# Moving the partition-shifted sign copies of the later chunks from VectorE to GpSimd in the first convolution phase

A Trainium2 kernel in raw Bass, reviewed for correctness before it was run.

## The reference

~~~python
import numpy as np
import jax
import jax.numpy as jnp
def _softmax(x, axis=-1):
    return jax.nn.softmax(x, axis=axis)
def _gelu(x):
    return jax.nn.gelu(x, approximate=True)
def _silu(x):
    return jax.nn.silu(x)
def _sigmoid(x):
    return jax.nn.sigmoid(x)
def _layernorm(x, axis=-1, eps=1e-5):
    m = jnp.mean(x, axis=axis, keepdims=True)
    v = jnp.var(x, axis=axis, keepdims=True)
    return (x - m) / jnp.sqrt(v + eps)
def _scatter_add(tgt, idx, src, axis=0):
    return tgt.at[idx].add(src)
def _segment_sum(src, seg, n):
    return jax.ops.segment_sum(src, seg, n)
kernel_name = 'mk_conv_preact_d4_conv_nhwc32_db3b4f'
def setup_inputs(seed: int = 0):
    np.random.seed(seed)
    _w = jnp.asarray
    def _rec_inputs():
        import jax
        import jax.numpy as jnp
        _gk = jax.random.key(seed)
        x = -0.0001636 + 1 * jax.random.normal(jax.random.fold_in(_gk, 1), (16, 224, 224, 32), jnp.float32)
        return x
    x = _rec_inputs()
    def _L0_conv_setup():
        import jax, jax.numpy as jnp
        import numpy as np
        MAX_OFFSET = 28
        key = jax.random.key(seed)
        k1, k2, k3 = jax.random.split(key, 3)
        B, H, Wd, C = (64, 224, 224, 32)
        x = jax.random.normal(k1, (B, H, Wd, C), dtype=jnp.float32)
        W = jax.random.normal(k2, (C, 2), dtype=jnp.float32)
        b = jax.random.normal(k3, (2,), dtype=jnp.float32)
        return {'x': x, 'W': W, 'b': b, 'y': 224}
    _L0_conv_all = _L0_conv_setup()
    _L0_conv_in = {k: v for k, v in _L0_conv_all.items() if k in ('W', 'b', )}
    del _L0_conv_all
    def _L1_conv_setup():
        import jax, jax.numpy as jnp
        from jax import lax
        import numpy as np
        @jax.custom_vjp
        def ste_sign(x):
            return jnp.where(x >= 0, 1.0, -1.0).astype(x.dtype)
        def _ste_fwd(x):
            return (ste_sign(x), x)
        def _ste_bwd(x, g):
            return (g * (jnp.abs(x) <= 1.0).astype(g.dtype),)
        ste_sign.defvjp(_ste_fwd, _ste_bwd)
        key = jax.random.key(seed)
        k1, k2 = jax.random.split(key)
        B, H, Wd, Cin = (16, 256, 256, 32)
        M, kh, kw, Cout = (4, 3, 3, 32)
        x = jax.random.normal(k1, (B, H, Wd, Cin), dtype=jnp.float32)
        W = jax.random.normal(k2, (M, kh, kw, Cin, Cout), dtype=jnp.float32)
        b = jnp.zeros((M, Cout), dtype=jnp.float32)
        return {'x': x, 'W': W, 'b': b}
    _L1_conv_all = _L1_conv_setup()
    _L1_conv_in = {k: v for k, v in _L1_conv_all.items() if k in ('W', 'b', )}
    del _L1_conv_all
    def _L2_conv_setup():
        import jax, jax.numpy as jnp
        import numpy as np
        KX = 32
        KY = 32
        def dct_matrix(N):
            n = jnp.arange(N, dtype=jnp.float32)
            k = n[:, None]
            D = jnp.cos(jnp.pi * (n[None, :] + 0.5) * k / N)
            scale = jnp.where(jnp.arange(N) == 0, jnp.sqrt(1.0 / N), jnp.sqrt(2.0 / N))
            return (D * scale[:, None]).astype(jnp.float32)
        key = jax.random.key(seed)
        ks = jax.random.split(key, 5)
        B, nX, nY, dv = (16, 256, 256, 32)
        x = jax.random.normal(ks[0], (B, nX, nY, dv), dtype=jnp.float32)
        R_real = jax.random.uniform(ks[1], (KX, KY, dv, dv), dtype=jnp.float32)
        R_imag = jax.random.uniform(ks[2], (KX, KY, dv, dv), dtype=jnp.float32)
        W = jax.random.normal(ks[3], (dv, dv), dtype=jnp.float32) * (1.0 / np.sqrt(dv))
        b = jax.random.normal(ks[4], (dv,), dtype=jnp.float32) * 0.05
        return {'x': x, 'R_real': R_real, 'R_imag': R_imag, 'W': W, 'b': b}
    _L2_conv_all = _L2_conv_setup()
    _L2_conv_in = {k: v for k, v in _L2_conv_all.items() if k in ('R_real', 'R_imag', 'W', 'b', )}
    del _L2_conv_all
    def _L3_conv_setup():
        import jax, jax.numpy as jnp
        import numpy as np
        KX = 32
        KY = 32
        def dct_matrix(N):
            n = jnp.arange(N, dtype=jnp.float32)
            k = n[:, None]
            D = jnp.cos(jnp.pi * (n[None, :] + 0.5) * k / N)
            scale = jnp.where(jnp.arange(N) == 0, jnp.sqrt(1.0 / N), jnp.sqrt(2.0 / N))
            return (D * scale[:, None]).astype(jnp.float32)
        key = jax.random.key(seed)
        ks = jax.random.split(key, 5)
        B, nX, nY, dv = (16, 256, 256, 32)
        x = jax.random.normal(ks[0], (B, nX, nY, dv), dtype=jnp.float32)
        R_real = jax.random.uniform(ks[1], (KX, KY, dv, dv), dtype=jnp.float32)
        R_imag = jax.random.uniform(ks[2], (KX, KY, dv, dv), dtype=jnp.float32)
        W = jax.random.normal(ks[3], (dv, dv), dtype=jnp.float32) * (1.0 / np.sqrt(dv))
        b = jax.random.normal(ks[4], (dv,), dtype=jnp.float32) * 0.05
        return {'x': x, 'R_real': R_real, 'R_imag': R_imag, 'W': W, 'b': b}
    _L3_conv_all = _L3_conv_setup()
    _L3_conv_in = {k: v for k, v in _L3_conv_all.items() if k in ('R_real', 'R_imag', 'W', 'b', )}
    del _L3_conv_all
    return {
        "x": x,
        "L0_conv_W": _L0_conv_in["W"],
        "L0_conv_b": _L0_conv_in["b"],
        "L1_conv_W": _L1_conv_in["W"],
        "L1_conv_b": _L1_conv_in["b"],
        "L2_conv_R_real": _L2_conv_in["R_real"],
        "L2_conv_R_imag": _L2_conv_in["R_imag"],
        "L2_conv_W": _L2_conv_in["W"],
        "L2_conv_b": _L2_conv_in["b"],
        "L3_conv_R_real": _L3_conv_in["R_real"],
        "L3_conv_R_imag": _L3_conv_in["R_imag"],
        "L3_conv_W": _L3_conv_in["W"],
        "L3_conv_b": _L3_conv_in["b"],
    }
def reference(x, L0_conv_W, L0_conv_b, L1_conv_W, L1_conv_b, L2_conv_R_real, L2_conv_R_imag, L2_conv_W, L2_conv_b, L3_conv_R_real, L3_conv_R_imag, L3_conv_W, L3_conv_b):
    import jax
    import jax.numpy as jnp
    def _L0_conv_ref(x, W, b, y):
        import jax, jax.numpy as jnp
        import numpy as np
        MAX_OFFSET = 28
        B, H, Wd, C = x.shape
        mean_feat = jnp.mean(x, axis=(1, 2))
        offsets = mean_feat @ W + b
        offsets = jnp.clip(offsets, 0, MAX_OFFSET).astype(jnp.int32)
        dy, dx = (offsets[:, 0], offsets[:, 1])
        idx = jnp.arange(y)
        src_i = idx[None, :] - dy[:, None]
        src_j = idx[None, :] - dx[:, None]
        vi = (src_i >= 0) & (src_i < H)
        vj = (src_j >= 0) & (src_j < Wd)
        ci = jnp.clip(src_i, 0, H - 1)
        cj = jnp.clip(src_j, 0, Wd - 1)
        bidx = jnp.arange(B)[:, None, None]
        gathered = x[bidx, ci[:, :, None], cj[:, None, :], :]
        mask = (vi[:, :, None] & vj[:, None, :])[..., None]
        return jnp.where(mask, gathered, jnp.zeros((), x.dtype))
    def _L1_conv_ref(x, W, b):
        import jax, jax.numpy as jnp
        from jax import lax
        import numpy as np
        @jax.custom_vjp
        def ste_sign(x):
            return jnp.where(x >= 0, 1.0, -1.0).astype(x.dtype)
        def _ste_fwd(x):
            return (ste_sign(x), x)
        def _ste_bwd(x, g):
            return (g * (jnp.abs(x) <= 1.0).astype(g.dtype),)
        ste_sign.defvjp(_ste_fwd, _ste_bwd)
        xq = ste_sign(x)
        wq = ste_sign(W)
        w_sum = wq.sum(axis=0)
        y = lax.conv_general_dilated(xq, w_sum, window_strides=(1, 1), padding='SAME', dimension_numbers=('NHWC', 'HWIO', 'NHWC'))
        return y + b.sum(axis=0)
    def _L2_conv_ref(x, R_real, R_imag, W, b):
        import jax, jax.numpy as jnp
        import numpy as np
        KX = 32
        KY = 32
        def dct_matrix(N):
            n = jnp.arange(N, dtype=jnp.float32)
            k = n[:, None]
            D = jnp.cos(jnp.pi * (n[None, :] + 0.5) * k / N)
            scale = jnp.where(jnp.arange(N) == 0, jnp.sqrt(1.0 / N), jnp.sqrt(2.0 / N))
            return (D * scale[:, None]).astype(jnp.float32)
        B, nX, nY, dv = x.shape
        R = R_real + 1j * R_imag
        D = dct_matrix(nY)
        v = jnp.moveaxis(x, -1, -3)
        v = jnp.einsum('kn,bcxn->bcxk', D, v)
        v = jnp.fft.rfft(v, axis=-2, norm='ortho')
        vt = v[..., :KX, :KY]
        vt = jnp.einsum('ijab,ejab->eiab', R, vt)
        nXf = nX // 2 + 1
        spec = jnp.zeros((B, dv, nXf, nY), dtype=vt.dtype).at[..., :KX, :KY].set(vt)
        u = jnp.fft.irfft(spec, n=nX, axis=-2, norm='ortho')
        u = jnp.einsum('kn,bcxk->bcxn', D, u)
        v_out = jnp.moveaxis(u, -3, -1)
        w = x @ W.T + b
        return jax.nn.relu(v_out + w)
    def _L3_conv_ref(x, R_real, R_imag, W, b):
        import jax, jax.numpy as jnp
        import numpy as np
        KX = 32
        KY = 32
        def dct_matrix(N):
            n = jnp.arange(N, dtype=jnp.float32)
            k = n[:, None]
            D = jnp.cos(jnp.pi * (n[None, :] + 0.5) * k / N)
            scale = jnp.where(jnp.arange(N) == 0, jnp.sqrt(1.0 / N), jnp.sqrt(2.0 / N))
            return (D * scale[:, None]).astype(jnp.float32)
        B, nX, nY, dv = x.shape
        R = R_real + 1j * R_imag
        D = dct_matrix(nY)
        v = jnp.moveaxis(x, -1, -3)
        v = jnp.einsum('kn,bcxn->bcxk', D, v)
        v = jnp.fft.rfft(v, axis=-2, norm='ortho')
        vt = v[..., :KX, :KY]
        vt = jnp.einsum('ijab,ejab->eiab', R, vt)
        nXf = nX // 2 + 1
        spec = jnp.zeros((B, dv, nXf, nY), dtype=vt.dtype).at[..., :KX, :KY].set(vt)
        u = jnp.fft.irfft(spec, n=nX, axis=-2, norm='ortho')
        u = jnp.einsum('kn,bcxk->bcxn', D, u)
        v_out = jnp.moveaxis(u, -3, -1)
        w = x @ W.T + b
        return jax.nn.relu(v_out + w)
    def _gn(v, G=16, eps=1e-5):
        B_, H_, W_, C_ = v.shape
        g = v.reshape(B_, H_, W_, G, C_ // G)
        m = jnp.mean(g, axis=(1, 2, 4), keepdims=True)
        s = jnp.var(g, axis=(1, 2, 4), keepdims=True)
        return ((g - m) / jnp.sqrt(s + eps)).reshape(v.shape)
    def _ln_c(v, eps=1e-6):
        m = jnp.mean(v, axis=-1, keepdims=True)
        s = jnp.var(v, axis=-1, keepdims=True)
        return (v - m) / jnp.sqrt(s + eps)
    def _ln_t(v, eps=1e-5):
        m = jnp.mean(v, axis=-1, keepdims=True)
        s = jnp.var(v, axis=-1, keepdims=True)
        return (v - m) / jnp.sqrt(s + eps)
    def _to_tokens(v):
        B_, H_, W_, C_ = v.shape
        return v.reshape(B_, H_ * W_, C_)
    def _from_tokens(t, like):
        return t.reshape(like.shape)
    x = x + _L0_conv_ref(_gn(x), L0_conv_W, L0_conv_b, 224)
    x = x + _L1_conv_ref(_gn(x), L1_conv_W, L1_conv_b)
    x = x + _L2_conv_ref(_gn(x), L2_conv_R_real, L2_conv_R_imag, L2_conv_W, L2_conv_b)
    x = x + _L3_conv_ref(_gn(x), L3_conv_R_real, L3_conv_R_imag, L3_conv_W, L3_conv_b)
    return x
_drawn_inputs = setup_inputs
def setup_inputs(seed=0):
    import zlib
    import numpy as np
    out = dict(_drawn_inputs(seed))
    spreads = {'L1_conv_b': (0.0, 0.8)}
    factors = {'L2_conv_R_real': 7.011,
     'L2_conv_R_imag': 7.058,
     'L2_conv_W': 3.229,
     'L2_conv_b': 64.0,
     'L3_conv_R_real': 7.056,
     'L3_conv_R_imag': 7.104,
     'L3_conv_W': 3.208,
     'L3_conv_b': 64.0}
    for name, (base, spread) in spreads.items():
        noise = np.random.default_rng([zlib.crc32(name.encode()), seed]).standard_normal(out[name].shape)
        drawn = base * np.exp(spread * noise) if base else spread * noise
        out[name] = jnp.asarray(drawn.astype(out[name].dtype))
    for name, factor in factors.items():
        out[name] = (out[name] * factor).astype(out[name].dtype)
    return out
~~~

## The kernel before

This version passed the check below.

Parts that the change does not touch are left out, as marked.

~~~python
import concourse.bass as bass
from concourse import mybir
from contextlib import ExitStack
import numpy as np
f32 = mybir.dt.float32
bf16 = mybir.dt.bfloat16
i32 = mybir.dt.int32
ALU = mybir.AluOpType
ACT = mybir.ActivationFunctionType
AX = mybir.AxisListType
SIZE = 224
C = 32
P = 128
HR = SIZE // 2
QG = P // C
NBLK = SIZE // QG
BANK = 512
MODES = 32
KP = 2 * MODES
MAXOFF = 28
EPS = 1e-5
NPIX = SIZE * SIZE // QG
RP = SIZE + 4
CMB = MAXOFF // QG
SECOND = NBLK - 32
SKIP = 32 - SECOND
def constants():
# ... lines 28 to 33 left out
    fwd = fwd.reshape(KP, 2, HR).transpose(2, 1, 0)
    dct = np.cos(np.pi * (r[None, :] + 0.5) * n[:, None] / SIZE)
    dct *= np.where(n == 0, root, np.sqrt(2.0 / SIZE))[:, None]
    dctf = dct.reshape(MODES, 7, 2, 16).transpose(1, 3, 2, 0).reshape(HR, 2, MODES)
    inv = (wave * np.where(n == 0, 1.0, 2.0)[:, None]).reshape(KP, SIZE)
    invs = np.zeros((KP, 2, QG, 32))
    for t in range(2):
# ... lines 41 to 56 left out
    ch = p % C
    pair = (ch[:, None] // 2 == ch[None, :] // 2) / (2.0 * QG)
    same = (ch[:, None] == ch[None, :]) / float(QG)
    out = {
        "k_fwd": fwd, "k_dctf": dctf, "k_dcti": np.tile(dct, (4, 1)),
        "k_invs": np.tile(invs.reshape(KP, 2, P), (2, 1, 1)), "k_rowf": rows.reshape(P, 2, KP),
        "k_colf": cols.reshape(P, 4, KP),
        "k_ident": np.eye(P), "k_pair": pair, "k_pairn": pair / NPIX, "k_same": same,
        "k_rows": np.tile(np.arange(MAXOFF), (P, 1)), "k_cols": QG * np.arange(CMB)[None, :] + (p // C)[:, None],
# ... lines 66 to 69 left out
class Semaphores:
    def __init__(self, nc):
        self.nc, self.made = nc, []
    def new(self, name):
        self.made.append(self.nc.alloc_semaphore(name))
# ... lines 75 to 77 left out
    def __exit__(self, *failed):
        if failed[0] is None:
            self.nc.clear_and_free_semaphores(self.made)
            self.nc.all_engine_barrier()
def load_constants(nc, sb, tag, names):
    out = {}
    with Semaphores(nc) as sems, nc.Block() as block:
        const_loaded = sems.new(tag + "const_loaded")
        for key, (src, shape) in names.items():
# ... lines 87 to 95 left out
def shift_conv_forward(nc, NB, x, w1, b1, w0, b0, con, statm, xpad, x2s, spec):
    ctx = ExitStack()
    with Semaphores(nc) as sems, ctx:
        def sb(name, shape, dt=f32):
            return ctx.enter_context(nc.sbuf_tensor("A_" + name, shape, dt))
        def sem(name):
            return sems.new("A_" + name)
        STEPS = 7
        SLOTS = STEPS + 2
        V = 4 * STEPS
        RING = 4
        OUTS = 4
        TW = 32 * C
        CHJ = 14
        STEPN = 8 * SIZE
        image = [sb(f"image{i}", [P, NBLK, SIZE]) for i in range(2)]
        signa = sb("signa", [P, NBLK * RP], bf16)
        signb = sb("signb", [P, NBLK * RP], bf16)
        tin = [sb(f"tin{i}", [HR, TW]) for i in range(RING)]
        tout = [sb(f"tout{i}", [HR, 2, BANK]) for i in range(OUTS)]
# ... lines 116 to 138 left out
        wsum = early[:, 36 * C:45 * C].rearrange("p (t c) -> p t c", c=C)
        zrow = early[0:29, 48 * C:48 * C + BANK]
        wtap = early[:, 64 * C:68 * C].rearrange("p (g c) -> p g c", c=C)
        braw = early[0:4, 70 * C:74 * C].rearrange("p (g c) -> p g c", c=C)
        cwa = sb("cwa", [P, 3, 2 * C], bf16)
        cwb = sb("cwb", [P, 3, 2 * C], bf16)
        w0s = sb("w0s", [C, 2])
        b0s = sb("b0s", [P, 2])
        ones = sb("ones", [P, P])
        mones = sb("mones", [P, 1])
        bias = sb("bias", [P, 1])
        epst = sb("epst", [P, 1])
        def three(t):
            return t[:, :].rearrange("p (j r) -> p j r", r=RP)
        sa, sbb = three(signa), three(signb)
        sps = [ctx.enter_context(nc.psum_tensor(f"A_sps{i}", [P, BANK], f32)) for i in range(2)]
        cps = [ctx.enter_context(nc.psum_tensor(f"A_cps{i}", [P, BANK], f32)) for i in range(2)]
        aps = [ctx.enter_context(nc.psum_tensor(f"A_aps{i}", [P, BANK], f32)) for i in range(2)]
        vps = ctx.enter_context(nc.psum_tensor("A_vps", [P, BANK], f32))
        mps = ctx.enter_context(nc.psum_tensor("A_mps", [P, BANK], f32))
        in_full = [sem(f"in_full{i}") for i in range(RING)]
        pad_done = sem("pad_done")
        off_ready = sem("off_ready")
        off_seen = sem("off_seen")
        off_taken = sem("off_taken")
        shift_full = sem("shift_full")
        shift_added = sem("shift_added")
        a_full = sem("a_full")
        a_copied = sem("a_copied")
        fix_ready = sem("fix_ready")
        fix_step = sem("fix_step")
        fixed = sem("fixed")
        sign_full = sem("sign_full")
        conv_full = sem("conv_full")
        conv_added = sem("conv_added")
        tout_read = sem("tout_read")
        rowspec_full = sem("rowspec_full")
        col_read = sem("col_read")
        spec_full = sem("spec_full")
        spec_sb = sem("spec_sb")
        spec_stored = sem("spec_stored")
        stored = [sem(f"stored{i}") for i in range(OUTS)]
        mean_in = sem("mean_in")
        mean_out = sem("mean_out")
        var_in = sem("var_in")
        var_out = sem("var_out")
        nk_ready = sem("nk_ready")
        sq_done = sem("sq_done")
        step = sem("step")
        wload = sem("wload")
        setup = sem("setup")
        block = ctx.enter_context(nc.Block())
        x_pix = x.rearrange("b r q c -> (b r q) c")
        pad_pix = xpad.rearrange("r q c -> (r q) c")
        uses = [len(range(i, 2 * STEPS, OUTS)) for i in range(OUTS)]
        def ring_base(b):
            if isinstance(b, int):
                return {-1: V, 0: 2 * V}.get(b, 48 + 64 * b if b < NB - 1 else 48 + 64 * (NB - 2) + 36)
            return 48 + 64 * b
        def ring_o(b, v):
            if isinstance(b, int) and b >= NB - 2:
                return v + 8 if v >= 4 else v + 4
            first = 4 if isinstance(b, int) and b == 0 else 0
            return (8 * (v // 4) + v % 4 + 4 if v >= 4 else 4 + v) - first - (4 if first and v >= 4 else 0)
        def ring_x(b, v):
            if isinstance(b, int) and b == -1:
                return v
# ... lines 206 to 210 left out
        def _(sp):
# ... lines 212 to 254 left out
            def body(b, has_x, has_tail):
                sp.wait_ge(off_ready, b + 2)
                sp.sem_inc(off_seen, 1)
                dy = sp.value_load(offi[0:1, 0:1], min_val=0, max_val=MAXOFF)
                dx = sp.value_load(offi[0:1, 1:2], min_val=0, max_val=MAXOFF)
                back = dy * SIZE + dx
                sp.sem_inc(off_taken, 1)
                t = 0
                for s in range(1, SLOTS):
# ... lines 264 to 277 left out
            body(1, True, True)
            with sp.Fori(1, NB // 2 - 1) as i:
                body(2 * i, True, True)
                body(2 * i + 1, True, True)
# ... lines 282 to 286 left out
        def _(pe):
# ... lines 288 to 323 left out
            def conv(b, n):
                j0 = 2 * n
                chunk = max(0, -(-(j0 + 1 - (CHJ - 2)) // CHJ))
                pe.wait_ge(sign_full, 4 * b + min(chunk, 3) + 1)
                pe.wait_ge(conv_added, V * b + n + 1)
                for tap in range(3):
                    for g, (src, wts) in enumerate(((sa, cwa), (sbb, cwb))):
                        last = nc.tensor.matmul(cps[n % 2][64 * g:64 * g + 64, 0:2 * SIZE], wts[:, tap, :],
                                                src[:, j0:j0 + 2, 1 + tap:1 + tap + SIZE],
# ... lines 333 to 375 left out
            def spectrum(b, k0, base):
                for k in range(k0, k0 + 4):
                    turn_spec(b, k, base + ring_t(b, k) if base is not None else None)
                    if k > k0:
                        forward_cols(b, k - 1, base + ring_t(b, k - 1))
# ... lines 381 to 414 left out
            body(1, 1, True, True, True, True)
            with pe.Fori(1, NB // 2 - 1) as i:
                body(2 * i, 0, True, True, True, True)
                body(2 * i + 1, 1, True, True, True, True)
# ... lines 419 to 423 left out
        def _(act):
            for i in range(OUTS):
                act.sem_inc(stored[i], 16)
            def copy_x(par, v, seq):
                p, half, j0 = step_of(v)
# ... lines 429 to 497 left out
            body(1, 1, True, True, True, True)
            with act.Fori(1, NB // 2 - 1) as i:
                body(2 * i, 0, True, True, True, True)
                body(2 * i + 1, 1, True, True, True, True)
# ... lines 502 to 509 left out
        def _(dve):
            at = {"base": 0, "n": 0}
            def link(ins):
                at["n"] += 1
                ins.then_inc(step, 1)
                dve.wait_ge(step, at["base"] + at["n"])
            dve.sem_inc(shift_added, 2)
            dve.sem_inc(conv_added, 2)
            nc.vector.memset(zrow, 0.0).then_inc(setup, 1)
            dve.wait_ge(wload, 16 * 7)
            link(nc.vector.tensor_scalar(wraw, wraw, 0.0, None, ALU.is_ge))
            link(nc.vector.tensor_tensor(wraw[:, 0:2], wraw[:, 0:2], wraw[:, 2:4], ALU.add))
            link(nc.vector.tensor_tensor(wsum, wraw[:, 0], wraw[:, 1], ALU.add))
# ... lines 523 to 546 left out
            def statistics(b, i, par):
                if i == 0:
                    link(nc.vector.bn_aggr(mv[:], stat[:, :, :].rearrange("p n s -> p (n s)")))
                    dve.sem_inc(mean_in, 1)
                    return
                if i <= 3:
                    dve.wait_ge(mean_out, 4 * (b + 1) + 1 + i)
                if i == 1:
                    link(nc.vector.tensor_copy(sm[:, 0:2], mps[:, 2:4]))
                    link(nc.vector.tensor_tensor(sm[:, 10:11], mv[:, 0:1], sm[:, 0:1], ALU.subtract))
                    link(nc.vector.scalar_tensor_tensor(out=sm[:, 2:3], in0=sm[:, 10:11], scalar=sm[:, 10:11], in1=mv[:, 1:2],
                                                        op0=ALU.mult, op1=ALU.add))
                    dve.sem_inc(mean_in, 1)
                if i == 2:
                    link(nc.vector.tensor_copy(sm[:, 3:4], mps[:, 4:5]))
                    dve.sem_inc(var_in, 1)
                    dve.wait_ge(var_out, b + 2)
                    link(nc.vector.reciprocal(lin[par][:, 0:1], sm[:, 4:5]))
                    link(nc.vector.scalar_tensor_tensor(out=lin[par][:, 1:2], in0=sm[:, 0:1], scalar=-1.0,
                                                        in1=lin[par][:, 0:1], op0=ALU.mult, op1=ALU.mult))
                    link(nc.vector.scalar_tensor_tensor(out=sm[:, 11:12], in0=sm[:, 1:2], scalar=sm[:, 0:1],
                                                        in1=lin[par][:, 0:1], op0=ALU.subtract, op1=ALU.mult))
                    link(nc.vector.tensor_scalar(wsc[:], w0s[:], sm[0:C, 11:12], None, ALU.mult))
                    dve.sem_inc(mean_in, 1)
                if i == 3:
                    link(nc.vector.tensor_tensor(sm[:, 12:14], mps[:, 6:8], b0s[:], ALU.add))
# ... lines 573 to 579 left out
                    link(nc.vector.tensor_copy(offi[:], sm[:, 18:20]))
                    dve.sem_inc(off_ready, 1)
                    nc.vector.tensor_scalar(rmask[par][:], con["k_rows"][:], sm[:, 18:19], None, ALU.is_ge)
                    nc.vector.tensor_tensor(cbias[par][:], bias[:], lin[par][:, 1:2], ALU.add)
                    link(nc.vector.tensor_scalar(cmask[par][:], con["k_cols"][:], sm[:, 19:20], None, ALU.is_ge))
                    nc.vector.tensor_scalar(rowfix[par][:], rmask[par][:], -1.0, lin[par][:, 1:2], ALU.add, ALU.mult)
                    nc.vector.tensor_scalar(colfix[par][:], cmask[par][:], -1.0, lin[par][:, 1:2], ALU.add,
                                            ALU.mult).then_inc(fix_ready, 1)
            def add_shifted(b, par, v):
                p, half, j0 = step_of(v)
                t = sps[v % 2][:, 0:4 * HR].rearrange("p (j r) -> p j r", r=HR)
                dve.wait_ge(shift_full, V * (b + 1) + v + 1)
                if v in (0, 12):
                    dve.wait_ge(fixed, 2 * (b + 1) + (1 if v == 0 else 2))
                if half == 0:
                    link(nc.vector.tensor_tensor(t[:, :, 0:MAXOFF], t[:, :, 0:MAXOFF],
                                                 rmask[par][:, None, :].to_broadcast([P, 4, MAXOFF]), ALU.mult))
                nb = min(4, CMB - j0)
                if nb > 0:
                    link(nc.vector.tensor_tensor(t[:, 0:nb, :], t[:, 0:nb, :],
                                                 cmask[par][:, j0:j0 + nb, None].to_broadcast([P, nb, HR]), ALU.mult))
                dst = image[par][:, j0:j0 + 4, half * HR:(half + 1) * HR]
                nc.vector.scalar_tensor_tensor(out=dst, in0=t[:, :, :], scalar=lin[par][:, 0:1], in1=dst, op0=ALU.mult,
                                               op1=ALU.add, accum_out=addsum[:, v:v + 1]).then_inc(shift_added, 1)
            def add_conv(b, par, n):
                dve.wait_ge(conv_full, V * b + n + 1)
                dst = image[par][:, 2 * n:2 * n + 2, :]
                nc.vector.scalar_tensor_tensor(out=dst, in0=cps[n % 2][:, 0:2 * SIZE].rearrange("p (j r) -> p j r", r=SIZE),
                                               scalar=cbias[par][:], in1=dst, op0=ALU.add, op1=ALU.add,
                                               accum_out=convsum[:, n:n + 1]).then_inc(conv_added, 1)
            def center(b, par):
                dve.wait_ge(shift_added, V * (b + 2) + 2)
                link(nc.vector.tensor_reduce(sm[:, 8:9], addsum[:], AX.X, ALU.add))
                dve.sem_inc(mean_in, 1)
            def centered(b, par):
                dve.wait_ge(mean_out, 4 * (b + 1) + 5)
                link(nc.vector.tensor_copy(m1[par][:], mps[:, 8:9]))
                nc.vector.scalar_tensor_tensor(out=nk[par][:], in0=m1[par][:], scalar=-1.0, in1=cbias[par][:],
                                               op0=ALU.mult, op1=ALU.subtract).then_inc(nk_ready, 1)
            def signs(par, c):
                a, z = CHJ * c, CHJ * (c + 1)
                inner = slice(2, 2 + SIZE)
                link(nc.vector.tensor_scalar(sa[:, a:z, inner], image[par][:, a:z, :], m1[par][:], 2.0, ALU.is_ge, ALU.mult))
                link(nc.vector.tensor_copy(sbb[:, a:z, inner], sa[:, a:z, inner]))
                lo = max(a, 1)
                nc.vector.tensor_copy(sbb[0:32, lo - 1:z - 1, inner], sa[0:32, lo:z, inner])
                if c == 0:
                    nc.vector.memset(sa[96:128, 0, inner], 1.0)
                if c == 3:
                    nc.vector.memset(sbb[0:32, NBLK - 1, inner], 1.0)
                nc.vector.tensor_copy(sa[96:128, lo:z, inner], sbb[96:128, lo - 1:z - 1, inner]).then_inc(sign_full, 1)
            def image_statistics(b, par):
                dve.wait_ge(conv_added, (b + 1) * V + 2)
                dve.wait_ge(sq_done, 2 * (b + 1) * STEPS)
                link(nc.vector.tensor_reduce(sm[:, 20:21], convsum[:], AX.X, ALU.add))
                link(nc.vector.tensor_reduce(sm[:, 21:22], convsq[:], AX.X, ALU.add))
                mean = statm[:, bass.ds(b, 1), 0:1].rearrange("p o s -> p (o s)")
                var = statm[:, bass.ds(b, 1), 1:2].rearrange("p o s -> p (o s)")
                link(nc.vector.tensor_scalar(sm[:, 22:23], sm[:, 20:21], 1.0 / NPIX, None, ALU.mult))
                nc.vector.tensor_copy(mean, sm[:, 22:23])
                link(nc.vector.tensor_scalar(sm[:, 23:24], sm[:, 22:23], nk[par][:], None, ALU.add))
                link(nc.vector.tensor_tensor(sm[:, 24:25], sm[:, 23:24], sm[:, 23:24], ALU.mult))
                link(nc.vector.scalar_tensor_tensor(out=sm[:, 25:26], in0=sm[:, 21:22], scalar=1.0 / NPIX, in1=sm[:, 24:25],
                                                    op0=ALU.mult, op1=ALU.subtract))
                nc.vector.tensor_copy(var, sm[:, 25:26])
            def turn_spec(b):
                dve.wait_ge(spec_full, b + 1)
                if not isinstance(b, int) or b > 0:
                    dve.wait_ge(spec_stored, b * 16)
                nc.vector.transpose(specout.rearrange("p (k y) -> p k y", y=MODES),
                                    vps[:, :].rearrange("p (c k) -> p k c", c=C)).then_inc(spec_sb, 1)
            for v in range(V):
                last = measure(0, v, v)
            link(last)
            def body(b, par, has_v, has_s, has_x, has_tail):
                nxt = 1 - par
                for s in range(SLOTS):
                    if s == 0 and has_tail:
                        image_statistics(b - 1, nxt)
                    if s == 0 and has_s:
                        statistics(b, 0, nxt)
                    if s == 2 and has_tail:
                        turn_spec(b - 1)
                    for k in range(4):
                        if has_v and s < STEPS:
                            add_conv(b, par, 4 * s + k)
                        if s == 0 and has_s and k >= 1:
                            statistics(b, k, nxt)
                        if has_s and 1 <= s <= STEPS:
                            add_shifted(b, nxt, 4 * (s - 1) + k)
                        if has_x and s >= 3:
                            last = measure(par, 4 * (s - 3) + k, ring_base(b) + ring_x(b, 4 * (s - 3) + k))
                    if has_v and s in (0, 2, 4):
                        signs(par, s // 2 + 1)
                    if s == STEPS + 1 and has_s:
                        center(b, nxt)
                        centered(b, nxt)
                        signs(nxt, 0)
                        if has_x:
                            for k in range(4):
                                last = measure(par, V - 4 + k, ring_base(b) + ring_x(b, V - 4 + k))
                            link(last)
            body(-1, 1, False, True, True, False)
            body(0, 0, True, True, True, False)
            body(1, 1, True, True, True, True)
            PER = 52
            start = at["n"]
            with dve.Fori(1, NB // 2 - 1) as i:
                for par in range(2):
                    at["base"], at["n"] = start + 2 * (i - 1) * PER + par * PER, 0
                    body(2 * i + par, par, True, True, True, True)
                    assert at["n"] == PER, at["n"]
            at["base"], at["n"] = 0, start + (NB - 4) * PER
            body(NB - 2, 0, True, True, False, True)
            body(NB - 1, 1, True, False, False, True)
            image_statistics(NB - 1, 1)
            turn_spec(NB - 1)
        @block.gpsimd
        def _(pool):
            for g in range(QG):
                pool.dma_start(wraw[32 * g:32 * g + 32, :, :, :],
                               w1.rearrange("m h w i o -> i m (h w) o")).then_inc(wload, 16)
            pool.dma_start(braw[:, :, :], b1[:, None, :].to_broadcast([4, QG, C])).then_inc(wload, 16)
            pool.dma_start(w0s[:], w0).then_inc(wload, 16)
            pool.dma_start(b0s[:], b0[None, :].to_broadcast([P, 2])).then_inc(wload, 16)
            def fix(b, par):
                img = image[par]
                pool.wait_ge(fix_ready, b + 1)
                nc.gpsimd.tensor_tensor(img[:, 0:CMB, :], img[:, 0:CMB, :],
                                        colfix[par][:, :, None].to_broadcast([P, CMB, SIZE]), ALU.add).then_inc(fix_step, 1)
                nc.gpsimd.tensor_tensor(corner[:], rowfix[par][:, None, :].to_broadcast([P, CMB, MAXOFF]),
                                        cmask[par][:, :, None].to_broadcast([P, CMB, MAXOFF]), ALU.mult).then_inc(fix_step, 1)
                pool.wait_ge(fix_step, 2 * b + 2)
                nc.gpsimd.tensor_tensor(img[:, 0:CMB, 0:MAXOFF], img[:, 0:CMB, 0:MAXOFF], corner[:], ALU.add)
                for lo, hi in ((CMB, 24), (24, NBLK)):
                    nc.gpsimd.tensor_tensor(img[:, lo:hi, 0:MAXOFF], img[:, lo:hi, 0:MAXOFF],
                                            rowfix[par][:, None, :].to_broadcast([P, hi - lo, MAXOFF]),
                                            ALU.add).then_inc(fixed, 1)
            with pool.Fori(0, NB // 2) as i:
                fix(2 * i, 0)
                fix(2 * i + 1, 1)
def mix_modes(nc, NB, rre, rim, wt, bb, con, statm, gscale, spec, mixed, tag):
    ctx = ExitStack()
    with Semaphores(nc) as sems, ctx:
        def sb(name, shape, dt=f32):
            return ctx.enter_context(nc.sbuf_tensor("M" + tag + name, shape, dt))
        def sem(name):
            return sems.new("M" + tag + name)
        CH = 4
        CHUNKS = 16 // CH
        CM = CH * MODES
        raw = sb("raw", [P, NB, BANK])
        moving = sb("moving", [P, BANK, 2 * NB])
        wmode = [sb(f"wmode{i}", [P, 2 * C, CM]) for i in range(2)]
        mixd = sb("mixd", [P, NB, BANK])
        work = sb("work", [P, 6, NB])
        wts = sb("wts", [C, C])
        bcol = sb("bcol", [C, 1])
        wb = sb("wb", [C, NB])
        epst = sb("epst", [P, 1])
        ps = [ctx.enter_context(nc.psum_tensor(f"M{tag}ps{i}", [P, BANK], f32)) for i in range(4)]
        sps = ctx.enter_context(nc.psum_tensor(f"M{tag}sps", [P, BANK], f32))
        small_in = sem("small_in")
        w_full = [sem(f"w_full{i}") for i in range(2)]
        w_neg = sem("w_neg")
        used = sem("used")
        zeroed = sem("zeroed")
        mean_in, mean_out = sem("mean_in"), sem("mean_out")
        var_in, var_out = sem("var_in"), sem("var_out")
        gain = sem("gain")
        scaled_v, scaled_a = sem("scaled_v"), sem("scaled_a")
        step = sem("step")
        prod_full, prod_copied = sem("prod_full"), sem("prod_copied")
        turned, stored = sem("turned"), sem("stored")
# ... lines 754 to 757 left out
        def _(sp):
            for b in range(NB):
                sp.dma_start(raw[:, b, :], spec[b]).then_inc(small_in, 16)
            sp.dma_start(wts[:], wt).then_inc(small_in, 16)
            sp.dma_start(bcol[:], bb[:, None]).then_inc(small_in, 16)
            for k in range(CHUNKS):
                if k >= 2:
# ... lines 765 to 775 left out
            sp.wait_ge(stored, 16 * NB)
        @block.gpsimd
        def _(pool):
            nc.gpsimd.memset(moving[0:64, :, NB:2 * NB], 0.0)
            nc.gpsimd.memset(moving[64:128, :, 0:NB], 0.0).then_inc(zeroed, 1)
        @block.tensor
        def _(pe):
# ... lines 783 to 793 left out
            for k in range(CHUNKS):
# ... lines 795 to 807 left out
                if k < CHUNKS - 2:
                    pe.wait_ge(prod_full, n)
                    pe.sem_inc(used, 1)
        def scale_images(engine, images, op):
            for b in images:
                for high in range(2):
                    rows = slice(64 * high, 64 * high + 64)
                    last = op(moving[rows, :, high * NB + b], raw[rows, b, :], gscale[rows, b:b + 1])
            return last
# ... lines 817 to 833 left out
        def _(dve):
# ... lines 835 to 840 left out
            link(nc.vector.tensor_copy(work[:, 3, :], mean))
            dve.sem_inc(mean_in, 1)
            dve.wait_ge(mean_out, 1)
            link(nc.vector.tensor_copy(work[:, 5, :], sps[:, 0:NB]))
            link(nc.vector.tensor_tensor(work[:, 0, :], mean, work[:, 5, :], ALU.subtract))
            link(nc.vector.tensor_tensor(work[:, 0, :], work[:, 0, :], work[:, 0, :], ALU.mult))
            link(nc.vector.tensor_tensor(work[:, 0, :], work[:, 0, :], var, ALU.add))
            dve.sem_inc(mean_in, 1)
            dve.wait_ge(mean_out, 2)
            link(nc.vector.tensor_copy(work[:, 2, :], sps[:, NB:2 * NB]))
            dve.sem_inc(var_in, 1)
            dve.wait_ge(var_out, 1)
            link(nc.vector.reciprocal(gscale[:], work[:, 4, :]))
            link(nc.vector.scalar_tensor_tensor(out=work[:, 1, :], in0=work[:, 5, :], scalar=-1.0, in1=gscale[:],
                                                op0=ALU.mult, op1=ALU.mult))
            dve.sem_inc(mean_in, 1)
            dve.sem_inc(gain, 1)
            dve.wait_ge(small_in, 16 * (NB + 2))
            link(scale_images(dve, range(half_images),
                              lambda o, i, s: nc.vector.tensor_scalar(o, i, s, None, ALU.mult)))
            dve.wait_ge(scaled_a, 1)
            link(nc.vector.scalar_tensor_tensor(out=moving[0:32, 0, 0:NB], in0=work[0:32, 1, :], scalar=float(SIZE),
                                                in1=moving[0:32, 0, 0:NB], op0=ALU.mult, op1=ALU.add))
            dve.sem_inc(scaled_v, 1)
            dve.wait_ge(mean_out, 3)
            link(nc.vector.tensor_scalar(wb[:], sps[0:C, 2 * NB:3 * NB], bcol[:], float(SIZE), ALU.add, ALU.mult))
            for k in range(CHUNKS):
                dve.wait_ge(w_full[k % 2], 8 * 16 * (k // 2 + 1))
                for high in range(2):
                    g = 64 * high + 32
                    last = nc.vector.tensor_scalar(wmode[k % 2][g:g + 32, 0:32, :], wmode[k % 2][g:g + 32, 0:32, :],
                                                   -1.0, None, ALU.mult)
                last.then_inc(w_neg, 1)
            dve.wait_ge(prod_copied, 4 * CHUNKS)
# ... lines 875 to 883 left out
def third_layer(nc, NB, tag, wt, con, gscale, mixed, src, dst, statm, spec):
    ctx = ExitStack()
    with Semaphores(nc) as sems, ctx:
        def sb(name, shape, dt=f32):
            return ctx.enter_context(nc.sbuf_tensor(tag + name, shape, dt))
        def sem(name):
            return sems.new(tag + name)
        CHQ = 28
        CHUNKS = SIZE // CHQ
        RING = 4
        GROUPS = NBLK // 8
        EV = 2 * GROUPS
        PAIRQ = 64
        POUT = 4
        EVN = 4 * SIZE
# ... lines 899 to 912 left out
        wps = ctx.enter_context(nc.psum_tensor(tag + "wps", [P, 4, BANK], f32))
        aux = [ctx.enter_context(nc.psum_tensor(f"{tag}aux{i}", [P, 2, BANK], f32)) for i in range(2)]
# ... lines 915 to 943 left out
        def _(sp):
# ... lines 945 to 974 left out
            body(1, 1, False, False)
            with sp.Fori(1, NB // 2 - 1) as i:
                body(2 * i, 0, False, False)
                body(2 * i + 1, 1, False, False)
# ... lines 979 to 983 left out
        def _(pe):
# ... lines 985 to 1018 left out
            def body(b, par, first, last_image):
# ... lines 1020 to 1022 left out
                for k in range(GROUPS):
# ... lines 1024 to 1032 left out
                    for s in range(2):
# ... lines 1034 to 1036 left out
                        for lane in range(4):
                            rows = slice(32 * lane, 32 * lane + 32)
                            last = nc.tensor.matmul(block_columns(wps, lane, s),
                                                    ubuf[par][rows, t, QG * m:QG * m + QG, :],
# ... lines 1041 to 1054 left out
            body(1, 1, False, False)
            with pe.Fori(1, NB // 2 - 1) as i:
                body(2 * i, 0, False, False)
                body(2 * i + 1, 1, False, False)
# ... lines 1059 to 1066 left out
        def _(act):
            def store(b, par, k):
                cols = slice(2 * EVN * k, 2 * EVN * (k + 1))
                act.dma_start(dst[bass.ds(b, 1)].rearrange("o p m -> (o p) m")[:, cols],
                              im[par][:, cols]).then_inc(stored[par], 16)
# ... lines 1072 to 1083 left out
            body(1, 1, False)
            with act.Fori(1, NB // 2) as i:
                body(2 * i, 0, False)
                body(2 * i + 1, 1, False)
# ... lines 1088 to 1090 left out
        def _(dve):
            at = {"base": 0, "n": 0}
            def link(ins):
                at["n"] += 1
                ins.then_inc(step, 1)
                dve.wait_ge(step, at["base"] + at["n"])
            dve.sem_inc(unit_added, 2)
            nc.vector.memset(wblk[:], 0.0).then_inc(setup, 1)
            dve.wait_ge(setup, 1)
            dve.wait_ge(wload, 16 * QG)
            def scale_weights(b, par):
                col = gscale[:, b:b + 1] if isinstance(b, int) else gscale[:, bass.ds(b, 1)]
                nc.vector.tensor_scalar(wnorm[par][:], wblk[:], col, None, ALU.mult).then_inc(w_ready, 1)
            def turn_in(b, par, ch):
                slot = ch % RING
# ... lines 1106 to 1133 left out
            def add(b, par, e):
# ... lines 1135 to 1140 left out
                if e == 0:
                    dve.wait_ge(unit_added, b * EV + 3)
                    nc.vector.tensor_scalar(nk[par][:], sums[par][:, 0:1], -1.0 / EVN, None, ALU.mult).then_inc(nk_ready, 1)
            def statistics(b, par):
                at["base"], at["n"] = 4 * b, 0
# ... lines 1146 to 1149 left out
                var = statm[:, bass.ds(b, 1), 1:2].rearrange("p o s -> p (o s)")
                nc.vector.tensor_scalar(mean, sm[:, 0:1], 1.0 / NPIX, None, ALU.mult)
                link(nc.vector.tensor_scalar(sm[:, 2:3], sm[:, 0:1], 1.0 / NPIX, nk[par][:], ALU.mult, ALU.add))
                link(nc.vector.tensor_tensor(sm[:, 3:4], sm[:, 2:3], sm[:, 2:3], ALU.mult))
# ... lines 1154 to 1200 left out
            body(1, 1, False, False)
            with dve.Fori(1, NB // 2 - 1) as i:
                body(2 * i, 0, False, False)
                body(2 * i + 1, 1, False, False)
# ... lines 1205 to 1213 left out
            turn_spec(NB - 1, n, n % 2)
        @block.gpsimd
        def _(pool):
            pool.wait_ge(setup, 1)
            for g in range(QG):
                pool.dma_start(wblk[32 * g:32 * g + 32, 32 * g:32 * g + 32], wt).then_inc(wload, 16)
def last_layer(nc, NB, tag, wt, con, gscale, mixed, src, dst):
    ctx = ExitStack()
    with Semaphores(nc) as sems, ctx:
        def sb(name, shape, dt=f32):
            return ctx.enter_context(nc.sbuf_tensor(tag + name, shape, dt))
        def sem(name):
            return sems.new(tag + name)
        GROUPS = NBLK // 8
        EV = 2 * GROUPS
        EVN = 4 * SIZE
        GRP = 8 * SIZE
        PIECEQ = 64
        PIECES = 4
        OUTS = 2 * PIECES
        FREED = SECOND // 8
# ... lines 1235 to 1240 left out
        wps = ctx.enter_context(nc.psum_tensor(tag + "wps", [P, 4, BANK], f32))
        aux = [ctx.enter_context(nc.psum_tensor(f"{tag}aux{i}", [P, 2, BANK], f32)) for i in range(2)]
# ... lines 1243 to 1254 left out
        def _(sp):
# ... lines 1256 to 1264 left out
            def body(b, par):
                sp.wait_ge(aux_taken, 2 * b + 2)
                load_mixed(b + 2, par)
                for k in range(GROUPS):
# ... lines 1269 to 1272 left out
                    load(b + 2, par, k)
            with sp.Fori(0, NB // 2 - 1) as i:
                body(2 * i, 0)
                body(2 * i + 1, 1)
        @block.tensor
        def _(pe):
# ... lines 1279 to 1288 left out
            def body(b, par, last_image):
                pe.wait_ge(w_ready, b + 1)
                for k in range(GROUPS):
# ... lines 1292 to 1298 left out
                    for s in range(2):
# ... lines 1300 to 1302 left out
                        for lane in range(4):
                            rows = slice(32 * lane, 32 * lane + 32)
                            last = nc.tensor.matmul(block_columns(wps, lane, s),
                                                    ubuf[par][rows, t, QG * m:QG * m + QG, :],
# ... lines 1307 to 1334 left out
        def _(dve):
# ... lines 1336 to 1339 left out
            def scale_weights(b, par):
                col = gscale[:, b:b + 1] if isinstance(b, int) else gscale[:, bass.ds(b, 1)]
                nc.vector.tensor_scalar(wnorm[par][:], wblk[:], col, None, ALU.mult).then_inc(w_ready, 1)
            def turn_u(b, par, t):
                dve.wait_ge(aux_full, 2 * b + t + 1)
# ... lines 1345 to 1384 left out
        @block.gpsimd
        def _(pool):
            pool.wait_ge(setup, 1)
            for g in range(QG):
                pool.dma_start(wblk[32 * g:32 * g + 32, 32 * g:32 * g + 32], wt).then_inc(wload, 16)
def program(nc, ins, consts, out):
    NB = ins["x"].shape[0]
    ctx = ExitStack()
    with ctx:
        def sb(name, shape, dt):
            return ctx.enter_context(nc.sbuf_tensor(name, shape, dt))
        statm = sb("statm", [P, NB, 2], f32)
        gscale = sb("gscale", [P, NB], f32)
        xpad = nc.dram_tensor("xpad", [29 + HR, SIZE, C], f32).ap()
        spec = nc.dram_tensor("spec", [NB, P, BANK], f32).ap()
        mixed = nc.dram_tensor("mixed", [NB, P, BANK], f32).ap()
        x2s = nc.dram_tensor("x2s", [NB, SIZE, SIZE, C], f32).ap()
        x3s = nc.dram_tensor("x3s", [NB, P, NPIX], f32).ap()
        def phase(tag, names, run):
            with ExitStack() as inner:
                con = load_constants(nc, lambda n, s, d: inner.enter_context(nc.sbuf_tensor(n, s, d)), tag,
# ... lines 1406 to 1417 left out
_INS = ["x", "L0_conv_W", "L0_conv_b", "L1_conv_W", "L1_conv_b", "L2_conv_R_real", "L2_conv_R_imag", "L2_conv_W",
        "L2_conv_b", "L3_conv_R_real", "L3_conv_R_imag", "L3_conv_W", "L3_conv_b"]
def kernel(**inputs):
# ... lines 1421 to 1424 left out
    for name in _INS:
# ... lines 1426 to 1428 left out
        ins[name] = nc.dram_tensor(f"in_{name}", a.shape, mybir.dt.from_np(a.dtype), kind="ExternalInput").ap()
    for name, a in constants().items():
        arrays[name] = a
        consts[name] = nc.dram_tensor(name, a.shape, f32, kind="ExternalInput").ap()
    out = nc.dram_tensor("out_0", arrays["in_x"].shape, f32, kind="ExternalOutput").ap()
# ... lines 1434 to 1437 left out
~~~

## The change

In `shift_conv_forward`, VectorE builds the binarised image in `sa` and `sbb` in four chunks of 14 block rows, and each chunk ends with two 32-partition shifted copies. The change hands those copies to GpSimd for chunks 2 and 3, so that VectorE spends less time between convolution evacuations. VectorE announces the unshifted data through `sign_plain`. GpSimd performs the two copies, raises `sign_full` for TensorE, and interleaves this with the existing `fix` work for the next image.

~~~diff
--- before.py
+++ after.py
@@ -168,8 +168,11 @@
         fix_ready = sem("fix_ready")
         fix_step = sem("fix_step")
         fixed = sem("fixed")
         sign_full = sem("sign_full")
+        sign_plain = sem("sign_plain")
+        sign_seen = sem("sign_seen")
+        sign_step = sem("sign_step")
         conv_full = sem("conv_full")
         conv_added = sem("conv_added")
         tout_read = sem("tout_read")
         rowspec_full = sem("rowspec_full")
@@ -619,15 +622,19 @@
             def signs(par, c):
                 a, z = CHJ * c, CHJ * (c + 1)
                 inner = slice(2, 2 + SIZE)
                 link(nc.vector.tensor_scalar(sa[:, a:z, inner], image[par][:, a:z, :], m1[par][:], 2.0, ALU.is_ge, ALU.mult))
+                if c >= 2:
+                    link(nc.vector.tensor_copy(sbb[:, a:z, inner], sa[:, a:z, inner]))
+                    if c == 3:
+                        link(nc.vector.memset(sbb[0:32, NBLK - 1, inner], 1.0))
+                    dve.sem_inc(sign_plain, 1)
+                    return
                 link(nc.vector.tensor_copy(sbb[:, a:z, inner], sa[:, a:z, inner]))
                 lo = max(a, 1)
                 nc.vector.tensor_copy(sbb[0:32, lo - 1:z - 1, inner], sa[0:32, lo:z, inner])
                 if c == 0:
                     nc.vector.memset(sa[96:128, 0, inner], 1.0)
-                if c == 3:
-                    nc.vector.memset(sbb[0:32, NBLK - 1, inner], 1.0)
                 nc.vector.tensor_copy(sa[96:128, lo:z, inner], sbb[96:128, lo - 1:z - 1, inner]).then_inc(sign_full, 1)
             def image_statistics(b, par):
                 dve.wait_ge(conv_added, (b + 1) * V + 2)
                 dve.wait_ge(sq_done, 2 * (b + 1) * STEPS)
@@ -681,9 +688,9 @@
                             link(last)
             body(-1, 1, False, True, True, False)
             body(0, 0, True, True, True, False)
             body(1, 1, True, True, True, True)
-            PER = 52
+            PER = 53
             start = at["n"]
             with dve.Fori(1, NB // 2 - 1) as i:
                 for par in range(2):
                     at["base"], at["n"] = start + 2 * (i - 1) * PER + par * PER, 0
@@ -714,11 +721,30 @@
                 for lo, hi in ((CMB, 24), (24, NBLK)):
                     nc.gpsimd.tensor_tensor(img[:, lo:hi, 0:MAXOFF], img[:, lo:hi, 0:MAXOFF],
                                             rowfix[par][:, None, :].to_broadcast([P, hi - lo, MAXOFF]),
                                             ALU.add).then_inc(fixed, 1)
-            with pool.Fori(0, NB // 2) as i:
-                fix(2 * i, 0)
-                fix(2 * i + 1, 1)
+            def shift_signs(b, c):
+                a, z = CHJ * c, CHJ * (c + 1)
+                inner = slice(2, 2 + SIZE)
+                pool.wait_ge(sign_plain, 2 * b + c - 1)
+                pool.wait_ge(sign_full, 4 * b + c)
+                pool.sem_inc(sign_seen, 1)
+                nc.gpsimd.tensor_copy(sbb[0:32, a - 1:z - 1, inner], sa[0:32, a:z, inner]).then_inc(sign_step, 1)
+                pool.wait_ge(sign_step, 2 * b + c - 1)
+                pool.sem_inc(sign_seen, 1)
+                nc.gpsimd.tensor_copy(sa[96:128, a:z, inner], sbb[96:128, a - 1:z - 1, inner]).then_inc(sign_full, 1)
+            def body(b, par):
+                if par is not None:
+                    fix(b + 1, 1 - par)
+                    pool.wait_ge(fixed, 2 * b + 4)
+                for c in (2, 3):
+                    shift_signs(b, c)
+            fix(0, 0)
+            body(0, 0)
+            with pool.Fori(0, NB // 2 - 1) as i:
+                body(2 * i + 1, 1)
+                body(2 * i + 2, 0)
+            body(NB - 1, None)
 def mix_modes(nc, NB, rre, rim, wt, bb, con, statm, gscale, spec, mixed, tag):
     ctx = ExitStack()
     with Semaphores(nc) as sems, ctx:
         def sb(name, shape, dt=f32):
~~~

## The check

The check is the build for the chip, then a run in the instruction-level simulator with its race detector on. The run must end, and the outputs must be finite and agree with the reference within bounds. The ways it can end:

A. it passes
B. a data race: two accesses to the same memory (SBUF, PSUM or DRAM) that nothing orders, a PSUM bank conflict among them
C. a semaphore race: a wait that different increments can meet, or an increment or clear that is not ordered with a wait and can change what the wait sees
D. deadlock or hang: instructions wait on each other for ever, whether the build finds the cycle, the simulator stops, or the run times out
E. NaN or inf turns up in an output or on the way
F. wrong values: finite, but they differ from the reference by more than the check allows
G. a read of memory that was never written or still holds another tile's data, or an access out of bounds
H. the build refuses the kernel: no space, an operand or instruction that the hardware rules do not allow, or a check of the builder such as low-precision accumulation
I. the chip stops the program with an error

## The review, before the run

**`sign_full`, now raised by two engines.** This needs the closest look.
- TensorE waits for `4 * b + min(chunk, 3) + 1`, so the four increments of an image must come in order.
- VectorE raises it for c = 0 and 1. GpSimd waits `pool.wait_ge(sign_full, 4 * b + c)` before its own, so c = 2 follows value 4b+2 and c = 3 follows 4b+3.
- The next image's c = 0 is issued at `s == STEPS + 1`, after `add_conv(b, par, 27)`. That waits on conv 27. For j0 = 54, ceil(43/14) = 4 is capped at 3, so conv 27 waited for 4b+4.
- The chain GpSimd, TensorE, `conv_full`, VectorE therefore orders the increments fully. No threshold can be met by the wrong one.

**Other counts.**
- `sign_plain` rises twice per image and is awaited at 2b+1 and 2b+2.
- `sign_step` rises once per `shift_signs` and is awaited at the same values.
- `fixed` is 2(b+2) = 2b+4 after `fix(b + 1)`, matching `pool.wait_ge(fixed, 2 * b + 4)`.
- `sign_seen` is only incremented, from one engine, and nothing depends on it.

**VectorE `step` count.** Chunk 3's memset is now linked and chunks 0, 1 and 2 keep two links each. A body gains exactly one link, so 52 becomes 53. `start` is measured from the unrolled bodies. The value after the loop uses `(NB - 4) * PER`, which fits NB/2−2 trips of two bodies.

**GpSimd loop coverage.** `fix(0, 0)` and `body(0, 0)` come first. Seven trips then cover images 1 to 14 for NB = 16, and `body(NB - 1, None)` covers 15. Fixes run 0 to 15 once each, with parity `1 - par` for image b+1.

**Data overlap, chunk 2.**
- GpSimd writes `sbb[0:32, 27:41]` and `sa[96:128, 28:42]`. It reads `sa[0:32, 28:42]` and `sbb[96:128, 27:41]`.
- VectorE linked all of the plain data before `dve.sem_inc(sign_plain, 1)`. Row 27 came from chunk 1.
- TensorE, holding only 4b+2, reads up to n = 12, rows 24 and 25.
- VectorE's chunk 3 touches rows 42 to 55 only.

**Data overlap, chunk 3.**
- GpSimd writes `sbb[0:32, 41:55]` and `sa[96:128, 42:56]`.
- TensorE at 4b+3 stops at n = 19, row 39.
- The linked memset writes `sbb[0:32, 55]`, outside the copied rows.
- The two copies of a chunk use different partitions, and `sign_step` separates them as well.

**Reuse by the next image.** VectorE's first new write follows the evacuation of conv 27, so every TensorE read has ended. Both GpSimd copies have also ended, because the second waits on `sign_step` and then raises `sign_full`.

**Deadlock.**
- GpSimd runs `fix(b + 1)` before `shift_signs(b, 2)`. That fix needs `fix_ready` b+2, raised by VectorE at s = 0, k = 3 of body b.
- VectorE raises `sign_plain` for chunk 2 at the end of s = 2, and first needs its result for conv 13 at s = 3.
- Chunk 3 is announced at s = 4 and first needed by conv 20 at s = 5.
- Conv 13 already had to wait for the same VectorE position, so the only added dependency is a fix that depends on s = 0. No cycle forms.
- `add_shifted` waits on `fixed` at s = 1 and s = 4. Fixes are never queued behind a shift that needs later VectorE work: `fix(b + 2)` is not ready until body b+1.

**Operand rules and values.** The copies are bf16 SBUF to SBUF on partitions 0–31 and 96–127, with input and output on the same partitions and no PSUM. Each GpSimd core stays on its own 16 partitions, so the cross-core hazard on the Trainium skill's "GPSIMD Engine Reference" page does not arise. The copied values are unchanged. VectorE and GpSimd may block each other on the shared port, which costs only time. Three more semaphores in this phase stay under the 256 on the core, of which some are reserved.

**Least trusted place.** The shared `sign_full` across engines, together with the dynamic waits in the new GpSimd loop.

Chances: A 0.89, B 0.03, C 0.03, D 0.02, E 0.003, F 0.01, G 0.004, H 0.01, I 0.003.

Forecast: A

## The result

The version passed the check. It also gave the right result on a Trainium2 chip.

## An earlier try

An earlier version of this change failed with a data race:

~~~text
RaceCondition: Serialization hazard (Pool instruction with Q7 core 6 reading SBUF partitions 96-111 then Pool instruction with Q7 core 0 reading SBUF partitions 96-111): the earlier instruction is Pool instruction #22 and engine Pool is only synchronized with Pool instructions through #21 when the current instruction issues; two Q7 cores both reading, or both writing, the same 16 SBUF partitions at the same time can corrupt data and hang the Pool engine (seen on trn2 hardware). Make the Pool engine wait for the earlier instruction's completion before it issues the current one.
Earlier instruction:
I-11726 :  PL TensorTensor out=[dt.float32@A_image1_set+5376:[[12544, 128], [224, 32], [1, 28]]] in=[dt.float32@A_image1_set+5376:[[12544, 128], [224, 32], [1, 28]], dt.float32@A_rowfix1_set:[[28, 128], [0, 32], [1, 28]]] op=AluOpType.add  update:S[A_fixed]++1
Current instruction:
I-11729 :  PL TensorCopy out=[dt.bfloat16@A_signa_set+1232114:[[12768, 32], [228, 14], [1, 224]]] in=[dt.bfloat16@A_signb_set+1231886:[[12768, 32], [228, 14], [1, 224]]]  update:S[A_sign_full]++1
~~~

From that version to this one:

~~~diff
--- before.py
+++ after.py
@@ -164,18 +164,20 @@
         shift_full = sem("shift_full")
         shift_added = sem("shift_added")
         a_full = sem("a_full")
         a_copied = sem("a_copied")
         fix_ready = sem("fix_ready")
         fix_step = sem("fix_step")
         fixed = sem("fixed")
         sign_full = sem("sign_full")
         sign_plain = sem("sign_plain")
+        sign_seen = sem("sign_seen")
+        sign_step = sem("sign_step")
         conv_full = sem("conv_full")
         conv_added = sem("conv_added")
         tout_read = sem("tout_read")
         rowspec_full = sem("rowspec_full")
         col_read = sem("col_read")
         spec_full = sem("spec_full")
         spec_sb = sem("spec_sb")
         spec_stored = sem("spec_stored")
         stored = [sem(f"stored{i}") for i in range(OUTS)]
@@ -616,19 +618,22 @@
                 dve.wait_ge(mean_out, 4 * (b + 1) + 5)
                 link(nc.vector.tensor_copy(m1[par][:], mps[:, 8:9]))
                 nc.vector.scalar_tensor_tensor(out=nk[par][:], in0=m1[par][:], scalar=-1.0, in1=cbias[par][:],
                                                op0=ALU.mult, op1=ALU.subtract).then_inc(nk_ready, 1)
             def signs(par, c):
                 a, z = CHJ * c, CHJ * (c + 1)
                 inner = slice(2, 2 + SIZE)
                 link(nc.vector.tensor_scalar(sa[:, a:z, inner], image[par][:, a:z, :], m1[par][:], 2.0, ALU.is_ge, ALU.mult))
                 if c >= 2:
-                    nc.vector.tensor_copy(sbb[:, a:z, inner], sa[:, a:z, inner]).then_inc(sign_plain, 1)
+                    link(nc.vector.tensor_copy(sbb[:, a:z, inner], sa[:, a:z, inner]))
+                    if c == 3:
+                        link(nc.vector.memset(sbb[0:32, NBLK - 1, inner], 1.0))
+                    dve.sem_inc(sign_plain, 1)
                     return
                 link(nc.vector.tensor_copy(sbb[:, a:z, inner], sa[:, a:z, inner]))
                 lo = max(a, 1)
                 nc.vector.tensor_copy(sbb[0:32, lo - 1:z - 1, inner], sa[0:32, lo:z, inner])
                 if c == 0:
                     nc.vector.memset(sa[96:128, 0, inner], 1.0)
                 nc.vector.tensor_copy(sa[96:128, lo:z, inner], sbb[96:128, lo - 1:z - 1, inner]).then_inc(sign_full, 1)
             def image_statistics(b, par):
                 dve.wait_ge(conv_added, (b + 1) * V + 2)
@@ -678,19 +683,19 @@
                         centered(b, nxt)
                         signs(nxt, 0)
                         if has_x:
                             for k in range(4):
                                 last = measure(par, V - 4 + k, ring_base(b) + ring_x(b, V - 4 + k))
                             link(last)
             body(-1, 1, False, True, True, False)
             body(0, 0, True, True, True, False)
             body(1, 1, True, True, True, True)
-            PER = 50
+            PER = 53
             start = at["n"]
             with dve.Fori(1, NB // 2 - 1) as i:
                 for par in range(2):
                     at["base"], at["n"] = start + 2 * (i - 1) * PER + par * PER, 0
                     body(2 * i + par, par, True, True, True, True)
                     assert at["n"] == PER, at["n"]
             at["base"], at["n"] = 0, start + (NB - 4) * PER
             body(NB - 2, 0, True, True, False, True)
             body(NB - 1, 1, True, False, False, True)
@@ -715,25 +720,28 @@
                 nc.gpsimd.tensor_tensor(img[:, 0:CMB, 0:MAXOFF], img[:, 0:CMB, 0:MAXOFF], corner[:], ALU.add)
                 for lo, hi in ((CMB, 24), (24, NBLK)):
                     nc.gpsimd.tensor_tensor(img[:, lo:hi, 0:MAXOFF], img[:, lo:hi, 0:MAXOFF],
                                             rowfix[par][:, None, :].to_broadcast([P, hi - lo, MAXOFF]),
                                             ALU.add).then_inc(fixed, 1)
             def shift_signs(b, c):
                 a, z = CHJ * c, CHJ * (c + 1)
                 inner = slice(2, 2 + SIZE)
                 pool.wait_ge(sign_plain, 2 * b + c - 1)
-                nc.gpsimd.tensor_copy(sbb[0:32, a - 1:z - 1, inner], sa[0:32, a:z, inner])
-                if c == 3:
-                    nc.gpsimd.memset(sbb[0:32, NBLK - 1, inner], 1.0)
+                pool.wait_ge(sign_full, 4 * b + c)
+                pool.sem_inc(sign_seen, 1)
+                nc.gpsimd.tensor_copy(sbb[0:32, a - 1:z - 1, inner], sa[0:32, a:z, inner]).then_inc(sign_step, 1)
+                pool.wait_ge(sign_step, 2 * b + c - 1)
+                pool.sem_inc(sign_seen, 1)
                 nc.gpsimd.tensor_copy(sa[96:128, a:z, inner], sbb[96:128, a - 1:z - 1, inner]).then_inc(sign_full, 1)
             def body(b, par):
                 if par is not None:
                     fix(b + 1, 1 - par)
+                    pool.wait_ge(fixed, 2 * b + 4)
                 for c in (2, 3):
                     shift_signs(b, c)
             fix(0, 0)
             body(0, 0)
             with pool.Fori(0, NB // 2 - 1) as i:
                 body(2 * i + 1, 1)
                 body(2 * i + 2, 0)
             body(NB - 1, None)
 def mix_modes(nc, NB, rre, rim, wt, bb, con, statm, gscale, spec, mixed, tag):
~~~

## Which parts matter

Each of these was run through the same check:

- the change without its part at lines 623 to 623 (from `link(nc.vector.tensor_copy(sbb[:, a:z, inner], sa[:, a:z, inner]))`) of the kernel before: was refused by the build ("AssertionError: 52 /   line 1427, in phase: run(con) /   line 1429, in <lambda>: lambda con: shift_conv_forward(nc, NB, ins["x"], ins["L1_conv_W"], ins["L1_conv_b"], ins["L0_conv_W"],")
- the change without its part at lines 718 to 720 (from `with pool.Fori(0, NB // 2) as i:`) of the kernel before: deadlocked ("DeadlockException: Deadlock detected! / simulate(): machine quiescent with 18 timeline(s) still parked — deadlock: /   core 0 I-11771: parked on SemWait { wait: SyncWait { sync_type: semaphore, id: 112, ant_name: Some("A_fix_ready"), wait_mode: sem_ge_reg, wait_value: None, wait_reg: Some("Pool_tmp_11768") }, receive_overhead_ns: 35 }")

## Why

The result is A. The riskiest place is one engine, Pool, running two kinds of work: `fix` on all 128 partitions and the shifted copies on 32.

**Fix, then copy.** The earlier try raced here. Its message pairs a `fix` instruction, in which Q7 core 6 reads partitions 96–111, with a copy in which core 0 reads those same partitions.
- The copy's offsets identify chunk 2. 96 × 12768 + 28 × 228 + 2 = 1232114 is `sa[96:128, 28, 2]`.
- The earlier instruction starts at row 24 (5376 / 224), so it is the second of the two pieces that raise `fixed`.
- The two share no bytes. They share partitions, served by different cores.

The "through #21" in the message follows from the code. VectorE raises `sign_plain` for chunk 2 at the end of s = 2. By then `add_shifted` has waited for the first `fixed` increment (v = 0, at s = 1). It waits for the second only at v = 12, at s = 4.

So `sign_plain` for chunk 2 carried order for the first piece and not the second. The passing version adds `pool.wait_ge(fixed, 2 * b + 4)`. `fix(b + 1)` brings `fixed` to exactly that value. With 2b + 3 the wait itself would not cover the second piece. Whether the `sign_step` wait, on a copy issued after that piece, would then cover the second copy was not run.

**Copy, then the next fix.** After chunk 3's copy on partitions 96–127, for images up to NB − 3, the next Pool work is `fix(b + 2)`, which waits for `fix_ready` at b + 3. VectorE raises that in body b + 1, after evacuating conv 27 of image b. That conv waited for `sign_full` at 4b + 4, which the copy raised. The chain closes without an extra wait. After image NB − 2 the next work is chunk 2 of image NB − 1, whose `sign_plain` also follows conv 27 of image NB − 2.

**Order of `sign_full`.** Two engines raise it. Pool waits for 4b + c before each copy pair, so the values come as 4b + 1 to 4b + 4. VectorE's next increment follows conv 27. The convs give the same order: conv 6 needs 4b + 2, conv 13 needs 4b + 3 and conv 20 needs 4b + 4.

**The two copies of a chunk.** `sign_step` makes Pool wait for the first copy before issuing the second. The second carries `sign_full`, so TensorE sees both. In the earlier try the first copy carried no increment.

**Producing the increments.** With the old Pool loop left in place, nothing raises `sign_full` for chunks 2 and 3, and the run deadlocked. In code order, VectorE meets `add_conv` for conv 13 of image 0 in `body(0, 0)`, before the `statistics` of `body(1, 1)` that would raise `fix_ready` for image 2. TensorE cannot start conv 13 without `sign_full` at 3, so VectorE waits for TensorE. Pool stays parked on `fix_ready`, as the message says. That it is image 2's fix is worked out from the code.

**The `step` count.** A body now has nine sign links: two for each chunk plus the memset. Before it had eight, so 52 becomes 53. Without the new branch the build stopped with "AssertionError: 52".

**Not settled.** The earlier try reported only its first fault, and several edits followed together. No run isolates the `fixed` wait, `sign_step`, `sign_seen`, the `sign_full` wait or the move of the memset to VectorE. Some may be redundant.

## On a chip

This version also gave the right result on a Trainium2 chip. In general a simulator pass leaves open how the eight Q7 cores drift apart on silicon: the Trainium skill's "GPSIMD Engine Reference" says consecutive Pool instructions are no barrier between cores, and the tool message speaks of corruption or a hang. One right chip run does not exclude a fault that depends on timing; here the ordering rests on the waits in the code.

## The review in hindsight

The forecast was right. The steps that decided it hold: the `sign_full` order through conv 27, the row ranges of each chunk, the 53 links and the absence of a cycle with `fix`.

One step was wrong: "Each GpSimd core stays on its own 16 partitions, so the cross-core hazard on the Trainium skill's "GPSIMD Engine Reference" page does not arise." The earlier try shows core 0 reading partitions 96–111 for a copy that starts at partition 96, while a 128-partition instruction reads them with core 6. The review assumed that the mapping from core to partition is the same for every instruction, whatever its start partition.

A line in the code invited the question. `pool.wait_ge(fixed, 2 * b + 4)` guards no data: `fix` touches `image`, `corner`, `rowfix`, `colfix` and `cmask`, while `shift_signs` touches `sa` and `sbb`. The review checked the wait's value but not what it was for. In the earlier try a hazard between cores did arise: not the stale read which that page describes, but two cores reading the same partitions. This wait orders that pair, which the review did not say.

## What to carry to other kernels

When work moves to GpSimd, check every pair of Pool instructions, adjacent or not, that touch the same partitions with no completion wait between them, above all where their start partitions differ, and even when they share no bytes. Trace which increment an indirect wait really carries: here `sign_plain` for chunk 2 covered the first `fixed` increment and not the second. Ask of each wait that guards no shared data what else it orders.
